# A change to a kernel

A Trainium2 kernel in raw Bass. Each change is traced through the code before it is run; then its result is given, and at the end why.

## The inputs

From the reference program:

~~~python
kernel_name = 'mk_flamingo_gated_d1_seqx_r4_33f162'
~~~

The reference program's inputs, by name, type and shape:

~~~text
x: float32 [4, 512, 512]
ctx_1024: float32 [4, 512, 256]
g_xattn: float32 [1]
g_ffn: float32 [1]
L0_xattn_in_proj_w: float32 [512, 256]
L0_xattn_conv_w: float32 [512, 4]
L0_xattn_conv_b: float32 [512]
L0_xattn_x_proj_w: float32 [48, 512]
L0_xattn_dt_proj_w: float32 [512, 16]
L0_xattn_dt_proj_b: float32 [512]
L0_xattn_A_log: float32 [512, 16]
L0_xattn_D: float32 [512]
L0_ffn_w1: float32 [2048, 512]
L0_ffn_g1: float32 [512]
L0_ffn_w2: float32 [2048, 512]
L0_ffn_g2: float32 [512]
L0_ffn_w3: float32 [512, 2048]
L0_ffn_g3: float32 [2048]
~~~

## The kernel

This version passes the check below. Parts that the changes do not touch are left out, as marked.

~~~python
from contextlib import ExitStack
import numpy as np
import concourse.bass as bass
from concourse import mybir
F32 = mybir.dt.float32
BF16 = mybir.dt.bfloat16
F16 = mybir.dt.float16
F8 = mybir.dt.float8e4
ALU = mybir.AluOpType
ACT = mybir.ActivationFunctionType
AX = mybir.AxisListType
P = 128
B, L, D = 4, 512, 512
DM, NS, DR, DC = 256, 16, 16, 4
H = 2048
ET = D // P
Q = 4
NH = NS // 4
KQ = B * ET
NT = B * L // P
LAG_F, LAG_G, LAG_O = ET, ET + 1, ET + 2
TAIL = KQ - LAG_F
# ... lines 23 to 38 left out
LN_EPS, RMS_EPS = 1e-5, 1e-8
def ring_order():
# ... lines 41 to 44 left out
    for k in range(KQ):
        b, et = divmod(k, ET)
        f, g = k - LAG_F, k - LAG_G
        for q in range(Q):
            s = Q * k + q
            if q == 0:
                if k + AHEAD < KQ:
                    jobs.append(("inproj", k + AHEAD))
                if et == ET - 1 and b + 1 < B:
# ... lines 54 to 63 left out
            if q == 3 and et == 2 and b + 2 < B:
# ... lines 65 to 76 left out
    for ft in range(TAIL, NT):
# ... lines 78 to 89 left out
def flamingo_block(nc, x, ctx_in, g_xattn, g_ffn, in_proj_w, conv_w, conv_b, x_proj_w, dt_proj_w, dt_proj_b,
                   A_log, D_skip, w1, g1, w2, g2, w3, g3, out):
    scratch = nc.dram_tensor("bc_scratch", [B, 2 * NS, L], F32).ap()
    with ExitStack() as ctx:
        def sb(name, shape, dt=F32):
            return ctx.enter_context(nc.sbuf_tensor(name, shape, dt))
        def psum(name, shape, dt=F32):
            return ctx.enter_context(nc.psum_tensor(name, shape, dt))
        def sem(name):
            return ctx.enter_context(nc.semaphore(name))
# ... lines 100 to 104 left out
        w_inT = sb("w_inT", [P, DM // P, D])
        w_xT = sb("w_xT", [P, ET, DR + 2 * NS])
        w_dtT = sb("w_dtT", [DR, D])
# ... lines 108 to 115 left out
        g1b = sb("g1b", [P, D])
        odd_inv = g1b[:, 0:24].rearrange("p (j m) -> p j m", m=3)
        g2b = sb("g2b", [P, D])
        g3b = sb("g3b", [P, H])
        w1T = sb("w1T", [P, ET, H], F8)
        w2T = sb("w2T", [P, ET, H], F8)
        w3T = sb("w3T", [P, H // P, D], F8)
# ... lines 123 to 125 left out
        at = sb("at", [P, 8, 3])
        alpha = sb("alpha", [P, 3])
        at_mask = sb("at_mask", [P, 3], mybir.dt.uint32)
        half_neg = sb("half_neg", [P, 1])
        minus_magic = sb("minus_magic", [P, 1])
        ctxT = sb("ctxT", [P, DM // P, L])
        u = sb("u", [P, UB, L])
        xdbl = sb("xdbl", [DR + 2 * NS, L])
        delta = sb("delta", [P, 2, L])
        dl_rep = sb("dl_rep", [P, 2, L])
        du = sb("du", [P, 2, L])
        relu = sb("relu", [P, L])
        bc_rep = sb("bc_rep", [P, 3, NH, L])
        dA = sb("dA", [P, 2, NH, L])
        hb = sb("hb", [P, 4, NH, L])
        yz = sb("yz", [P, L])
# ... lines 142 to 151 stand in the diff
        fsc = sb("fsc", [P, 4, 3])
        a12 = sb("a12", [P, 2, D])
        am = sb("am", [P, 2])
        aq = sb("aq", [P, 4, 2])
        deq = sb("deq", [P, 4, 2])
        a12T = sb("a12T", [P, 2, ET, P], BF16)
        h = sb("h", [P, H])
        up_sb = sb("up_sb", [P, H])
        h_ss = sb("h_ss", [P, 3])
        h_max = sb("h_max", [P, 2])
        h_sc = sb("h_sc", [P, 6])
        h_deq = sb("h_deq", [P, 1])
        hT = sb("hT", [P, H // P, P], BF16)
        ring = [psum(f"ring{j}", [P, 512]) for j in range(NB)]
        dbu_ps = psum("dbu_ps", [P, 2, L])
        du_ps = psum("du_ps", [P, L])
# ... lines 168 to 176 left out
        ld_xt = [sem(f"ld_xt{j}") for j in range(2)]
# ... lines 178 to 206 left out
        tap_diag = sem("tap_diag")
        skip_mm = sem("skip_mm")
        du_bc = sem("du_bc")
        exp_done = sem("exp_done")
        dbu_done = sem("dbu_done")
        scan_done = sem("scan_done")
        hc_half = sem("hc_half")
        hc_done = sem("hc_done")
        hc_first = sem("hc_first")
        hc_last = sem("hc_last")
        h_last = sem("h_last")
        h_gain_last = sem("h_gain_last")
        a_tail = sem("a_tail")
        sum_done = sem("sum_done")
        yz_done = sem("yz_done")
# ... lines 222 to 232 stand in the diff
        fbias = sem("fbias")
        xn_done = sem("xn_done")
        a_mul = sem("a_mul")
        a_scale = sem("a_scale")
        a_quant = sem("a_quant")
        aT_done = sem("aT_done")
        silu_done = sem("silu_done")
        deq_done = sem("deq_done")
        up_done = sem("up_done")
        h_pool = sem("h_pool")
        h_tail = sem("h_tail")
        hss_done = sem("hss_done")
        h_mul = sem("h_mul")
        h_ms = sem("h_ms")
        h_rstd = sem("h_rstd")
# ... lines 248 to 281 left out
        def low_half(words):
            return words.bitcast(F16).rearrange("p (d half) -> p d half", half=2)[:, :, 0]
        def chunk_src(c):
            m, r = divmod(c, 4)
            if m < 2:
                w = (w1, w2)[m]
                return w[512 * r:512 * (r + 1), :].rearrange("(t p) d -> p t d", p=P)
            return w3[P * r:P * (r + 1), :].rearrange("p (t d) -> p t d", d=512)
        def chunk_buf(j):
            if j % WB == 1:
                return x1[:, 1, :, :]
            return (h, None, up_sb)[j % WB][:, :].rearrange("p (t d) -> p t d", t=4)
        def b_rep(b):
            return bc_rep[:, 2 * b % 3, :, :]
        def c_rep(b):
            return bc_rep[:, (2 * b + 1) % 3, :, :]
        def by_act(ft):
# ... lines 299 to 304 stand in the diff
            rows = h[:, 0:ET * DM] if b == B - 1 else a12[:, :, :].rearrange("p m d -> p (m d)")
            return rows.rearrange("p (t d) -> p t d", d=DM)
        def gained(ft):
            return up_sb[:, :]
        def rows_of(ft):
            if ft <= TAIL:
                return a12[:, :, :]
            j = ft - TAIL - 1
            return dA[:, j // 2, 2 * (j % 2):2 * (j % 2) + 2, :]
        def rows_T(ft):
            if ft <= TAIL:
                return a12T[:, :, :, :]
            return b_rep(B - 1)[:, ft - TAIL - 1, :].bitcast(BF16).rearrange("p (m a b) -> p m a b", m=2, a=ET)
        def whole_chunk(j):
            return chunk_buf(j).rearrange("p t d -> p (t d)")
        def chunk_ld(j):
            return ld_w[j % WB], 16 * (j // WB + 1)
        def wT_dst(c, i):
            m, r = divmod(c, 4)
            if m < 2:
                return (w1T, w2T)[m][:, i, 512 * r:512 * (r + 1)]
            return w3T[:, 4 * i:4 * i + 4, P * r:P * (r + 1)]
# ... lines 327 to 330 left out
        @block.sync
        def _(sp):
            win_nat = hb[:, 0, 0:2, :].rearrange("p a (t d) -> p (a t) d", d=DM)
            sp.dma_start(win_nat, in_proj_w.rearrange("(t p) d -> p t d", p=P)).then_inc(ld_win, 16)
            sp.dma_start(ctx_nat(0), ctx_in[0].rearrange("(t p) d -> p t d", p=P)).then_inc(ld_ctx, 16)
            sp.dma_start(gates[:, 0:1], g_xattn.partition_broadcast(P)).then_inc(ld_gate, 16)
            sp.dma_start(gates[:, 1:2], g_ffn.partition_broadcast(P)).then_inc(ld_gate, 16)
            sp.dma_start(hb[0:DR + 2 * NS, 1, 0, :], x_proj_w).then_inc(ld_wx, 16)
            sp.dma_start(hb[:, 2, 0, 0:ET * DR].rearrange("p (t r) -> p t r", r=DR),
                         dt_proj_w.rearrange("(t p) r -> p t r", p=P)).then_inc(ld_wx, 16)
            sp.dma_start(conv_col[:, :, :], conv_w.rearrange("(t p) c -> p t c", p=P)).then_inc(ld_small, 16)
            with nc.allow_non_contiguous_dma(reason="channel vectors as columns"):
                for col, vec in ((convb_col, conv_b), (dtb_col, dt_proj_b), (d_col, D_skip)):
                    sp.dma_start(col[:, :], vec.rearrange("(t p) -> p t", p=P)).then_inc(ld_small, 16)
                for lo in range(4):
# ... lines 346 to 351 stand in the diff
                sp.wait_ge(sc_out, 16 * (b + 1))
                if b >= 2:
                    sp.wait_ge(hc_done, 16 * (b - 1))
                for lo in range(4):
                    sp.dma_start(b_rep(b)[32 * lo:32 * lo + 32, :, :],
                                 scratch[b, NH * lo:NH * (lo + 1), :].partition_broadcast(32))\
                      .then_inc(ld_b[b % 2], 16)
            def load_c(b):
                if b >= 1:
                    sp.wait_ge(dbu_done, 32 * b)
                for lo in range(4):
                    sp.dma_start(c_rep(b)[32 * lo:32 * lo + 32, :, :],
                                 scratch[b, NS + NH * lo:NS + NH * (lo + 1), :].partition_broadcast(32))\
                      .then_inc(ld_c, 16)
            def bcast_delta(s):
                k, q = divmod(s, Q)
                if q == 0 or s == 1:
                    sp.wait_ge(delta_done, k + 1)
                if s >= 2:
                    sp.wait_ge(exp_done, 2 * (s - 1))
                for lo in range(4):
                    sp.dma_start(dl_rep[32 * lo:32 * lo + 32, s % 2, :], delta[32 * q:32 * q + 32, k % 2, :])\
                      .then_inc(ld_dl[s % 2], 16)
            def load_x1(b):
                if b == 1:
                    filled(sp, ("wT", WCH - WB + 1, 3))
                sp.dma_start(x1[:, b, :, :], x[b].rearrange("(t p) d -> p t d", p=P)).then_inc(ld_x1[b], 16)
            def reload_x1(ft):
                b, t = divmod(ft, ET)
                sp.wait_ge(st_out[b % XB], 16 * (ET * (b // XB - 1) + t + 1))
                sp.dma_start(x1[:, b % XB, t, :], x[b, P * t:P * (t + 1), :]).then_inc(ld_x1[b % XB], 16)
            def load_xt(k):
                b, et = divmod(k, ET)
                if k >= 2:
                    sp.wait_ge(yz_done, k - 1)
                sp.dma_start(xt[:, k % 2, :], x[b, P * et:P * (et + 1), :]).then_inc(ld_xt[k % 2], 16)
            def load_chunk(j):
                if WB <= j < WCH + WB:
                    sp.wait_ge(w_abs, j - WB + 1)
                if j >= WCH + WB:
                    filled(sp, ("wT", j - WCH - WB, 3))
                sp.dma_start(chunk_buf(j), chunk_src(j % WCH)).then_inc(chunk_ld(j)[0], 16)
            def store_out(ft):
                b, t = divmod(ft, ET)
                sp.wait_ge(o_done, ft + 1)
                sp.dma_start(out[b, P * t:P * (t + 1), :], x1[:, b % XB, t, :]).then_inc(st_out[b % XB], 16)
            sp.wait_ge(ctxT_done, 2)
            sp.dma_start(ctx_nat(1), ctx_in[1].rearrange("(t p) d -> p t d", p=P)).then_inc(ld_ctx, 16)
# ... lines 400 to 403 left out
            load_chunk(0)
            for k in range(KQ):
                b, et = divmod(k, ET)
                for q in range(Q):
                    s = Q * k + q
                    if q == 2 and 1 <= k and k + 1 < KQ:
                        load_xt(k + 1)
                    if s + 2 < Q * KQ:
                        bcast_delta(s + 2)
                    if s in (0, 1):
                        load_chunk(s + 1)
                    if s == 2:
                        load_xt(1)
                        load_x1(0)
                    if 13 <= s < 16:
# ... lines 419 to 424 stand in the diff
                    if s == 1 or s == Q * (LAG_G + 1) + 2:
                        nb = 2 if s == 1 else 3
                        sp.wait_ge(ctxT_done, 2 * nb)
                        if nb == 3:
                            sp.wait_ge(hss_done, 4)
                            sp.wait_ge(h_mul, 4)
                        sp.dma_start(ctx_nat(nb), ctx_in[nb].rearrange("(t p) d -> p t d", p=P))\
                          .then_inc(ld_ctx, 16)
                    if q == 0 and k >= LAG_O and k + 2 < NT:
                        reload_x1(k + 2)
                    if q == 3 and k >= LAG_G:
                        store_out(k - LAG_G)
                    for c in abs_chunks(s):
                        load_chunk(c + WB)
                    if TERN_AT < s <= TERN_AT + WCH - WB:
                        load_chunk(s - TERN_AT - 1 + WCH + WB)
                    if et == ET - 1 and b + 1 < B:
# ... lines 442 to 447 left out
            for b in range(min(B, XB)):
                uses = len(range(b, B, XB))
                sp.wait_ge(st_out[b], 16 * ET * uses)
        @block.gpsimd
        def _(pool):
            g = nc.gpsimd
            n = [0]
            def link(ins):
                n[0] += 1
                ins.then_inc(pool_seq, 1)
                pool.wait_ge(pool_seq, n[0])
            link(g.memset(ident[:, :], 0.0))
            g.affine_select(out=ident[:, :], in_=ident[:, :], compare_op=ALU.not_equal, fill=1.0, base=0,
                            pattern=[[-1, P]], channel_multiplier=1).then_inc(masks, 1)
            link(g.memset(ident16[:, :], 0.0))
            g.affine_select(out=ident16[:, :], in_=ident16[:, :], compare_op=ALU.not_equal, fill=1.0, base=0,
                            pattern=[[-1, P]], channel_multiplier=1).then_inc(ident16_done, 1)
            link(g.memset(sel_q[:, :], 0.0))
            sel = sel_q[:, :].rearrange("p (a e) -> p a e", e=32)
            for q in range(Q):
                ins = g.affine_select(out=sel, in_=sel, compare_op=ALU.not_equal, fill=1.0, base=-32 * q,
                                      pattern=[[0, 4], [-1, 32]], channel_multiplier=1)
                if q < Q - 1:
                    link(ins)
# ... lines 472 to 474 left out
            link(g.memset(sel_s[:, :], 0.0))
            for lo in range(4):
                link(g.affine_select(out=sel_s[:, :], in_=sel_s[:, :], compare_op=ALU.not_equal, fill=1.0,
                                     base=-32 * lo, pattern=[[-1, 32]], channel_multiplier=1))
            for j in range(8):
                link(g.memset(odd_inv[:, j, :], 1.0 / (2 * j + 3)))
            g.memset(ones[:, :], 1.0).then_inc(masks, 1)
            g.memset(half_neg[:, :], -0.5).then_inc(masks, 1)
            g.memset(minus_magic[:, :], -MAGIC).then_inc(masks, 1)
            def mul_du(k):
                pool.wait_ge(sp_log1p, k + 1)
                g.tensor_tensor(delta[:, k % 2, :], delta[:, k % 2, :], relu[:, :], ALU.add)\
# ... lines 487 to 501 left out
            def h_gain(ft, i):
# ... lines 503 to 508 left out
                g.tensor_tensor(gained(ft)[:, half], hidden(ft)[:, half], g3b[:, half], ALU.mult).then_inc(h_mul, 1)
# ... lines 510 to 514 left out
            def hidden_rstd(ft):
                pool.wait_ge(h_ms, ft + 1)
                g.tensor_tensor(h_sc[:, 1:2], h_sc[:, 0:1], half_neg[:, :], ALU.pow).then_inc(h_rstd, 1)
            def row_rstd(ft):
                pool.wait_ge(fvar, ft + 1)
                g.tensor_tensor(fsc[:, ft % 4, 1:2], fsc[:, ft % 4, 0:1], half_neg[:, :], ALU.pow).then_inc(frstd, 1)
            def times_c(s):
                if s % Q == 3 and s // Q >= LAG_F:
                    for half, done in ((0, hc_half), (1, hc_done)):
                        pool.wait_ge(scan_done, 2 * s + half + 1)
                        if half:
                            pool.wait_ge(hc_half, s // Q - LAG_F + 1)
                        part = hb[:, s % 4, 2 * half:2 * half + 2, :]
                        g.tensor_tensor(part, part, c_rep(s // 16)[:, 2 * half:2 * half + 2, :], ALU.mult).then_inc(done, 1)
                    return
                pool.wait_ge(scan_done, 2 * (s + 1))
                if s % 16 == 0:
                    pool.wait_ge(ld_c, 64 * (s // 16 + 1))
                g.tensor_tensor(hb[:, s % 4, :, :], hb[:, s % 4, :, :], c_rep(s // 16), ALU.mult)\
                 .then_inc(hc_done, 1)
            def diag_taps(m):
                if m == AHEAD + 1:
                    pool.wait_ge(ld_small, 64)
                else:
                    filled(pool, ("conv", m - 1))
                g.tensor_tensor(diag_w[:, :, :], ident[:, :].unsqueeze(1).to_broadcast([P, DC, P]),
                                conv_col[:, m % ET, :].unsqueeze(2).to_broadcast([P, DC, P]), ALU.mult).then_inc(tap_diag, 1)
            def first_half_c():
                s = Q * KQ - 1
# ... lines 544 to 552 stand in the diff
                    pool.wait_ge(w_inv_done, 1)
                g.tensor_scalar(whole_chunk(c), whole_chunk(c), w_inv[:, c // 4:c // 4 + 1], MAGIC,
                                ALU.mult, ALU.add).then_inc(w_tern, 1)
            def alpha_small():
                pool.wait_ge(w_mean, 1)
                link(g.tensor_tensor(at[:, 4, :], wm[:, :], wm[:, :], ALU.mult))
                link(g.tensor_tensor(at[:, 1, :], at[:, 4, :], odd_inv[:, 7, :], ALU.mult))
                for j in range(6, -1, -1):
                    link(g.tensor_tensor(at[:, 1, :], at[:, 1, :], odd_inv[:, j, :], ALU.add))
# ... lines 562 to 567 stand in the diff
                    s = Q * k + q
                    if s >= 1:
                        times_c(s - 1)
                    if TERN_AT <= s < TERN_AT + WCH:
                        tern(s - TERN_AT)
                    if s == TERN_AT:
                        alpha_small()
                    if q == 0 and gt >= 0:
                        times_up(gt, 0)
                        times_up(gt, 1)
                        if f % ET:
                            row_rstd(f)
                        h_gain(gt, 0)
                        h_gain(gt, 1)
                    if q == 2 and k + 1 + AHEAD < KQ:
                        diag_taps(k + 1 + AHEAD)
                    if q == 1:
                        if gt >= 0:
# ... lines 586 to 592 stand in the diff
                            mul_gains(f)
            first_half_c()
            times_up(TAIL - 1, 0)
            h_gain(TAIL - 1, 0)
            row_rstd(TAIL)
            row_rstd(TAIL + 1)
            pool.wait_ge(a_tail, 2)
            times_up(TAIL - 1, 1)
            row_rstd(TAIL + 2)
            h_gain(TAIL - 1, 1)
            row_rstd(TAIL + 3)
            hidden_rstd(TAIL - 1)
            mul_gains(TAIL + 1)
            for ft in range(TAIL, NT):
                if ft + 2 < NT:
                    mul_gains(ft + 2)
# ... lines 609 to 613 left out
        def _(act):
# ... lines 615 to 620 left out
            def copy_out(job, dst, src, done):
                filled(act, job)
                a.activation(dst, src, ACT.Copy).then_inc(done, 1)
# ... lines 624 to 631 left out
            def tap(m):
# ... lines 633 to 638 left out
                    act.wait_ge(skip_mm, m - UB + 1)
                if m > AHEAD:
                    a.activation(u[:, m % UB, :], bank(("inproj", m))[:, :], ACT.Copy).then_inc(tap_done, 1)
                    return
                a.activation(u[:, m % UB, :], bank(("inproj", m))[:, :], ACT.Identity, bias=convb_col[:, et:et + 1],
                             scale=conv_col[:, et, DC - 1:DC]).then_inc(tap_done, 1)
            def conv_evac(m):
                filled(act, ("conv", m))
                a.activation(u[:, m % UB, :], bank(("conv", m))[:, :], ACT.Identity, bias=convb_col[:, m % ET:m % ET + 1])\
                 .then_inc(conv_done, 1)
            def silu_u(m):
                act.wait_ge(conv_done, m + 1)
                a.activation(u[:, m % UB, :], u[:, m % UB, :], ACT.Silu).then_inc(u_done, 1)
            def row_stats(ft):
                n_sum = row_sums(ft)
                row = x1[:, (ft // ET) % XB, ft % ET, :]
# ... lines 655 to 684 stand in the diff
                if b >= 1:
                    act.wait_ge(sc_out, 16 * b)
                a.activation(xdbl[:, :], bank(job)[0:DR + 2 * NS, :], ACT.Copy).then_inc(xdbl_done, 1)
            def a_link(ins):
                n[0] += 1
                ins.then_inc(act_seq, 1)
                act.wait_ge(act_seq, n[0])
            def softplus(k):
                et, kk = k % ET, k % 2
                job = ("dt", k)
                if k >= 2:
                    act.wait_ge(ld_dl[0], 64 * (2 * (k - 1) - 1))
                    act.wait_ge(ld_dl[1], 64 * 2 * (k - 1))
                    act.wait_ge(du_done, k - 1)
                if k >= 1:
                    act.wait_ge(delta_done, k)
                filled(act, job)
                bias = dtb_col[:, et:et + 1]
                a.activation(delta[:, kk, :], bank(job)[:, :], ACT.Abs, bias=bias).then_inc(act_seq, 1)
                n[0] += 1
                a.activation(relu[:, :], bank(job)[:, :], ACT.Relu, bias=bias).then_inc(sp_relu, 1)
                act.wait_ge(act_seq, n[0])
                a_link(a.activation(delta[:, kk, :], delta[:, kk, :], ACT.Exp, scale=-1.0))
                a.activation(bank(job)[:, :], delta[:, kk, :], ACT.Copy, bias=1.0).then_inc(sp_w, 1)
# ... lines 709 to 715 left out
            def exps(s, halves=range(2)):
# ... lines 717 to 726 left out
                for half in halves:
                    for i in (2 * half, 2 * half + 1):
                        ins = a.activation(dA[:, s % 2, i, 1:L], dl[:, 1:L], ACT.Exp,
                                           scale=a_neg[:, s % 16, i:i + 1])
                    ins.then_inc(exp_done, 1)
            def gate_silu(ft, c):
# ... lines 733 to 737 left out
                a.activation(hidden(ft)[:, 512 * c:512 * c + 512], bank(job)[:, :], ACT.Silu,
                             scale=deq[:, ft % 4, 0:1]).then_inc(silu_done, 1)
            def scale_up(ft, c):
# ... lines 741 to 744 left out
                a.activation(up_sb[:, 512 * c:512 * c + 512], bank(job)[:, :], ACT.Copy,
                             scale=deq[:, ft % 4, 1:2]).then_inc(up_done, 1)
            def normalise(ft):
# ... lines 748 to 752 left out
                a.activation(rows_of(ft)[:, 1, :], x1[:, (ft // ET) % XB, ft % ET, :], ACT.Identity,
                             bias=fsc[:, ft % 4, 2:3], scale=fsc[:, ft % 4, 1:2]).then_inc(xn_done, 1)
            def quant(ft):
                act.wait_ge(a_scale, ft + 1)
                for i in range(2):
                    row = rows_of(ft)[:, i, :]
                    a.activation(row, row, ACT.Copy, bias=QMAGIC, scale=aq[:, ft % 4, i:i + 1]).then_inc(a_quant, 1)
# ... lines 760 to 772 left out
            def quant_hidden(ft, halves=range(2)):
                act.wait_ge(h_scale, ft + 1)
                for i in halves:
                    half = gained(ft)[:, H // 2 * i:H // 2 * (i + 1)]
                    a.activation(half, half, ACT.Copy, bias=QMAGIC, scale=h_sc[:, 4:5]).then_inc(h_quant, 1)
            def evac_aT(ft):
# ... lines 779 to 781 left out
                a.activation(rows_T(ft).rearrange("p m a b -> p (m a b)"), bank16(("aT", ft)), ACT.Copy,
                             bias=-OFFSET16).then_inc(aT_done, 1)
            def square_sum(ft, i):
# ... lines 785 to 793 left out
                a.activation(squares, hidden(ft)[:, H // 2 * i:H // 2 * (i + 1)], ACT.Square,
                             accum_out=h_ss[:, i:i + 1]).then_inc(hss_done, 1)
            def evac_hT(ft, halves):
                for j in halves:
                    job = ("hT", ft, j)
                    filled(act, job)
                    a.activation(hT[:, 8 * j:8 * j + 8, :].rearrange("p a b -> p (a b)"), bank16(job), ACT.Copy, bias=-OFFSET16)\
                     .then_inc(hT_act if j else hT_dve, 1)
            for k in range(KQ):
                b, et = divmod(k, ET)
                f, g = k - LAG_F, k - LAG_G
                for q in range(Q):
# ... lines 806 to 811 left out
                    if q == 3 and f >= 0 and by_act(f + 1):
# ... lines 813 to 815 left out
                    if q == 0 and g >= 0:
# ... lines 817 to 822 left out
                        if et == ET - 1 and b + 1 < B:
                            xproj_evac(b + 1)
                    elif q == 1 and f < 0:
                        softplus(k + 1)
                        exps(s + 1)
                    elif s + 1 < Q * KQ:
                        exps(s + 1)
                    if q == 0 and g < 0:
                        tap(k + AHEAD)
                        if et == ET - 1 and b + 1 < B:
                            xproj_evac(b + 1)
                    if q == 1:
                        if f >= 0 and k + 1 < KQ:
                            softplus(k + 1)
                        if k >= 1 and k + AHEAD < KQ:
# ... lines 838 to 845 stand in the diff
                        quant(f)
                    if q == 3 and et == 2 and b + 2 < B:
# ... lines 848 to 853 stand in the diff
                             .then_inc(wT_done, 1)
                    if q == 3:
                        silu_z(k)
                        if k == 0:
                            silu_u(ET)
                        if k + AHEAD < KQ:
                            silu_u(k + AHEAD)
                        if f >= 0:
                            for c in range(4):
                                if k == KQ - 1 and c == 3:
                                    normalise(TAIL)
                                gate_silu(f, c)
                                scale_up(f, c)
                        if k + 1 < KQ:
                            a.preload_act_table_set(EXP_LN)
                    for c in abs_chunks(s):
                        act.wait_ge(*chunk_ld(c))
                        a.activation(chunk_buf(c), chunk_buf(c), ACT.Abs, accum_out=wsum[:, c:c + 1])\
# ... lines 872 to 901 left out
        def _(dve):
            v = nc.vector
            n = [0]
            def mark(ins):
                n[0] += 1
                ins.then_inc(dve_seq, 1)
                return n[0]
            def after(count):
                dve.wait_ge(dve_seq, count)
            def link(ins):
                after(mark(ins))
            def conv_tap(m, shift):
                et = m % ET
                dve.wait_ge(tap_done, m + 1)
                filled(dve, ("inproj", m))
                dst = u[:, m % UB, shift:L]
# ... lines 918 to 933 stand in the diff
                v.scalar_tensor_tensor(w_ps[:, :], w_ps[:, :], -1.0, delta[:, k % 2, :],
                                       ALU.add, ALU.subtract).then_inc(sp_corr, 1)
            def log1p(k):
                dve.wait_ge(sp_corr, k + 1)
                v.scalar_tensor_tensor(delta[:, k % 2, :], bank(("dt", k))[:, :], -1.0, work[:, :],
                                       ALU.mult, ALU.add).then_inc(sp_log1p, 1)
            lost_digits(0)
            log1p(0)
            dve.wait_ge(sp_log1p, 1)
            v.tensor_tensor(delta[:, 0, :], delta[:, 0, :], relu[:, :], ALU.add).then_inc(delta_done, 1)
# ... lines 944 to 949 stand in the diff
                    dve.wait_ge(du_bc, s + 1)
                    if s % 16 == 0:
                        dve.wait_ge(ld_b[b % 2], 64 * (b // 2 + 1))
                if s + half >= 1:
                    dve.wait_ge(scan_done, 2 * s + half)
                v.tensor_tensor(dbu_ps[:, :, :], du_ps[:, :].unsqueeze(1).to_broadcast([P, 2, L]),
                                b_rep(b)[:, 2 * half:2 * half + 2, :], ALU.mult).then_inc(dbu_done, 1)
            def scan(s, half):
                dve.wait_ge(exp_done, 2 * s + half + 1)
                if half == 0 and s >= 4:
                    dve.wait_ge(sum_done, (s - 4) // 2 + 1)
                dve.wait_ge(dbu_done, 2 * s + half + 1)
                v.tensor_tensor_scan(hb[:, s % 4, 2 * half:2 * half + 2, :].rearrange("p a l -> p (a l)"),
                                     dA[:, s % 2, 2 * half:2 * half + 2, :].rearrange("p a l -> p (a l)"),
                                     dbu_ps[:, :, :].rearrange("p a l -> p (a l)"), 0.0,
                                     ALU.mult, ALU.add).then_inc(scan_done, 1)
            def evac_magic(job, dst, signal):
                filled(dve, job)
                v.tensor_scalar(dst, bank16(job), -OFFSET16, None, ALU.add).then_inc(signal, 1)
# ... lines 969 to 974 left out
            def add_scan(k):
# ... lines 976 to 983 left out
                v.scalar_tensor_tensor(dst, bank(job)[:, :].rearrange("p (t e) -> p t e", e=P),
                                       gates[:, 0:1], dst, ALU.mult, ALU.add).then_inc(x1_done, 1)
            def row_stats(ft):
                if ft % ET == 0:
                    dve.wait_ge(x1_done, ET * (ft // ET + 1))
                return v.bn_stats(fst[:, :], x1[:, (ft // ET) % XB, ft % ET, :])
            def row_aggr(ft):
                return v.bn_aggr(fmv[:, ft % 4, :], fst[:, :])
            def row_var(ft):
                if ft >= 4:
                    dve.wait_ge(xn_done, ft - 3)
                if by_act(ft):
                    dve.wait_ge(row_square, row_sums(ft))
                v.tensor_scalar(fsc[:, ft % 4, 0:1], fmv[:, ft % 4, 1:2],
                                (1.0 + RMS_EPS) / D if by_act(ft) else 1.0 + RMS_EPS, RMS_EPS * LN_EPS,
                                ALU.mult, ALU.add).then_inc(fvar, 1)
            def row_bias(ft):
                dve.wait_ge(frstd, ft + 1)
                v.tensor_scalar(fsc[:, ft % 4, 2:3], fmv[:, ft % 4, 0:1], fsc[:, ft % 4, 1:2],
                                1.0 if by_act(ft) else -1.0, ALU.mult, ALU.mult).then_inc(fbias, 1)
            def quant_scales(ft):
# ... lines 1005 to 1008 left out
                link(v.tensor_reduce(am[:, :], rows_of(ft), AX.X, ALU.max, apply_absolute_value=True))
                v.tensor_scalar(am[:, 0:1], am[:, 0:1], 1e-4, 1.0 / 127.0, ALU.max, ALU.mult)
                link(v.tensor_scalar(am[:, 1:2], am[:, 1:2], 1e-4, 1.0 / 127.0, ALU.max, ALU.mult))
# ... lines 1012 to 1026 left out
            def last_times_c():
                s = Q * KQ - 1
                dve.wait_ge(scan_done, 2 * (s + 1))
                dve.wait_ge(ld_c, 64 * B)
                v.tensor_tensor(hb[:, s % 4, 2:4, :], hb[:, s % 4, 2:4, :], c_rep(B - 1)[:, 2:4, :], ALU.mult).then_inc(hc_last, 1)
            def weight_scales():
                dve.wait_ge(w_abs, WCH)
                v.tensor_reduce(at[:, 7, :], wsum[:, :].rearrange("p (m c) -> p m c", c=4), AX.X, ALU.add)\
                 .then_inc(w_tot, 1)
                filled(dve, ("wsum", 0))
                v.tensor_scalar(wm[:, :], bank(("wsum", 0))[:, 0:3], 1.0 / (H * D), None, ALU.mult).then_inc(w_mean, 1)
                dve.wait_ge(w_mean, 1)
                link(v.tensor_scalar(at[:, 0, :], wm[:, :], RMS_EPS, None, ALU.add))
                link(v.tensor_scalar(at[:, 1, :], at[:, 0, :], 2 * ARTANH_HALF, None, ALU.mult))
                v.reciprocal(w_inv[:, :], at[:, 1, :]).then_inc(w_inv_done, 1)
                link(v.tensor_scalar(at[:, 2, :], wm[:, :], -1.0, 1.0, ALU.mult, ALU.add))
                link(v.reciprocal(at[:, 3, :], at[:, 2, :]))
                v.scalar_tensor_tensor(at[:, 5, :], wm[:, :], 1.0, at[:, 3, :], ALU.add, ALU.mult).then_inc(w_scale, 1)
            def alpha_large():
                link(v.tensor_scalar(at_mask[:, :], wm[:, :], 0.25, None, ALU.is_ge))
                dve.wait_ge(at_ln, 1)
                dve.wait_ge(at_series, 1)
                link(v.tensor_scalar(at[:, 7, :], at[:, 6, :], 0.5, None, ALU.mult))
                link(v.copy_predicated(alpha[:, :], at_mask[:, :], at[:, 7, :]))
                dve.wait_ge(gate_done, 1)
                link(v.tensor_tensor(alpha[:, 2:3], alpha[:, 2:3], gates[:, 1:2], ALU.mult))
            def gated_y(k):
                dve.wait_ge(sum_done, 2 * (k + 1))
                dve.wait_ge(z_done, k + 1)
                if k >= 1:
                    filled(dve, ("yzT", k - 1))
                v.tensor_tensor(yz[:, :], y_ps[:, :], xt[:, k % 2, :], ALU.mult).then_inc(yz_done, 1)
            def output(ft):
# ... lines 1060 to 1063 left out
                v.scalar_tensor_tensor(dst, bank(job)[:, :], h_deq[:, :], dst, ALU.mult, ALU.add).then_inc(o_done, 1)
            def hidden_deq(ft):
                if ft >= 1:
                    dve.wait_ge(o_done, ft)
                link(v.tensor_scalar(h_deq[:, :], h_sc[:, 3:4], alpha[:, 2:3], 1.0 / 127.0, ALU.mult, ALU.mult))
            def square_total(ft):
                dve.wait_ge(hss_done, 2 * (ft + 1))
                return mark(v.tensor_scalar(h_ss[:, 2:3], h_ss[:, 0:1], h_ss[:, 1:2], None, ALU.add))
            def mean_square(ft):
                v.tensor_scalar(h_sc[:, 0:1], h_ss[:, 2:3], 1.0 / H, RMS_EPS, ALU.mult, ALU.add).then_inc(h_ms, 1)
            def hidden_max(ft, i):
# ... lines 1075 to 1078 left out
                return mark(v.tensor_reduce(h_max[:, i:i + 1], gained(ft)[:, H // 2 * i:H // 2 * (i + 1)], AX.X, ALU.max,
                                            apply_absolute_value=True))
            def last_gain():
                half = slice(H // 2, H)
                dve.wait_ge(h_tail, 4 * (NT - TAIL))
                filled(dve, ("hT", NT - 2, 1))
                v.tensor_tensor(gained(NT - 1)[:, half], hidden(NT - 1)[:, half], g3b[:, H // 2:H], ALU.mult).then_inc(h_gain_last, 1)
            def quant_last():
                half = gained(NT - 1)[:, H // 2:H]
                dve.wait_ge(h_scale, NT)
                v.tensor_scalar(half, half, h_sc[:, 4:5], QMAGIC, ALU.mult, ALU.add).then_inc(h_last, 1)
            def hidden_scales(ft):
                link(v.tensor_scalar(h_sc[:, 2:3], h_max[:, 0:1], h_max[:, 1:2], None, ALU.max))
                dve.wait_ge(h_rstd, ft + 1)
                link(v.tensor_scalar(h_sc[:, 3:4], h_sc[:, 2:3], h_sc[:, 1:2], 1e-4, ALU.mult, ALU.max))
                link(v.reciprocal(h_sc[:, 5:6], h_sc[:, 3:4]))
                v.tensor_scalar(h_sc[:, 4:5], h_sc[:, 5:6], h_sc[:, 1:2], 127.0, ALU.mult, ALU.mult)\
# ... lines 1096 to 1113 stand in the diff
                conv_tap(m, 3).then_inc(conv_done, 1)
            for k in range(KQ):
                b, et = divmod(k, ET)
                f, g = k - LAG_F, k - LAG_G
                for q in range(Q):
                    s = Q * k + q
                    add_input(s, 0)
                    if q == 1:
                        if k == 0:
                            convolve(AHEAD)
                    if q == 2:
                        if f >= 0 and f % ET == 0:
                            row_bias(f)
                    scan(s, 0)
                    add_input(s, 1)
                    if q == 3 and g >= 0:
                        output(g)
                    if q == 1 and g >= 0:
                        ss = square_total(g)
                        hidden_max(g, 0)
                        after(ss)
                        mean_square(g)
                        top = hidden_max(g, 1)
                    if q == 0 and f >= 0 and f % ET:
                        row_var(f)
                    if q == 1 and f >= 0 and f % ET:
                        row_bias(f)
# ... lines 1141 to 1147 stand in the diff
                        weight_scales()
                    if s == ALPHA_AT:
                        alpha_large()
                    scan(s, 1)
# ... lines 1152 to 1173 stand in the diff
                        if f >= 0 and f % ET == 0:
                            link(row_stats(f))
                            link(row_aggr(f))
                            row_var(f)
                        if k == 0:
                            for shift in (1, 2):
                                link(conv_tap(ET, shift))
                            conv_tap(ET, 3).then_inc(conv_done, 1)
                    if q == 2:
                        if f >= 0:
                            dequant_scales(f)
                        if g >= 0:
                            hidden_deq(g)
            def rows(ft):
                link(row_stats(ft))
                link(row_aggr(ft))
                row_var(ft)
            def hidden_row_scales(ft):
                if ft == TAIL - 1:
                    hidden_max(ft, 0)
                after(square_total(ft))
                mean_square(ft)
                after(hidden_max(ft, 1))
# ... lines 1197 to 1233 left out
        def _(pe):
# ... lines 1235 to 1318 left out
            def gate_up(ft, c, s_next=None):
# ... lines 1320 to 1322 left out
                for m, (name, w) in enumerate((("gate", w1T), ("up", w2T))):
# ... lines 1324 to 1364 left out
            def keep_clock(job, ft, count):
                dst, done = take(job)
                for t in range(count):
                    mm(dst[:, :], rows_T(ft)[:, t % 2, t // 2 % ET, :], w1T[:, t % ET, 0:512], start=True, stop=True)
                return dst, done
            def transpose_yz(k):
                f = k + 1 - LAG_F
# ... lines 1372 to 1387 left out
            def down(ft, s_next=None):
# ... lines 1389 to 1395 left out
                for t in range(H // P):
# ... lines 1397 to 1400 left out
                    ins = mm(dst[:, :], hT[:, t, :], w3T[:, t, :], start=(t == 0), stop=(t == H // P - 1))
                ins.then_inc(done, 1)
            for k in range(KQ):
                b, et = divmod(k, ET)
                f, g = k - LAG_F, k - LAG_G
                for q in range(Q):
                    s = Q * k + q
                    if q == 0:
# ... lines 1409 to 1413 left out
                        if et == ET - 1 and b + 1 < B:
# ... lines 1415 to 1437 left out
                    if q == 3 and et == 2 and b + 2 < B:
# ... lines 1439 to 1489 left out
~~~

## The check

Each version is built for the chip and then run in the instruction-level simulator with its race detector on. The run must end, and the outputs must be finite and agree with the reference within bounds. A version can fail by a data race, a semaphore race, a deadlock, NaN or inf, wrong values, a read of memory that it has not written, or a refusal by the build. The simulator fills memory that was never written with NaN and refuses most reads of bytes that still belong to an earlier tile. The race detector takes semaphore waits and drains, with what follows from them, as order. Queue order serves between TensorE's matmuls and transposes, except in the row-tile case below; on another engine it does not order a compute instruction's write after an earlier compute instruction's read, whatever the distance. It also counts as data races, when nothing orders them, two engines on one PSUM bank and 32-partition quadrant, reads included; two matmuls from different row tiles of one tiling mode into one bank and quadrant; and two Pool instructions in which different Q7 cores both read or both write the same 16 partitions, the cores being counted from each operand's start partition. A wait on an engine's compute instruction covers its earlier compute instructions. Most reads of SBUF or PSUM bytes last written under another tensor's name are refused, padding included.

## Change 1, to the kernel above

~~~diff
--- before.py
+++ after.py
@@ -142,10 +142,11 @@
         work = sb("work", [P, L])
         squares = work[:, :].bitcast(BF16)
         xt = sb("xt", [P, 2, L])
-        zst = sb("zst", [P, 6])
-        zmv = sb("zmv", [P, 2])
+        zst = sb("zst", [P, KQ, 6])
+        zmv = sb("zmv", [P, KQ, 2])
+        z_scale = sb("z_scale", [P, KQ])
+        z_bias = sb("z_bias", [P, KQ])
         z_junk = sb("z_junk", [P, D], BF16)
-        zsc = sb("zsc", [P, 2, 3])
         x1 = sb("x1", [P, XB, ET, D])
         fst = sb("fst", [P, 6])
         fmv = sb("fmv", [P, 4, 2])
@@ -222,11 +223,10 @@
         x1_done = sem("x1_done")
         row_mean = sem("row_mean")
         row_square = sem("row_square")
-        z_mean = sem("z_mean")
-        z_square = sem("z_square")
-        zvar = sem("zvar")
-        zrstd = sem("zrstd")
-        zbias = sem("zbias")
+        ld_z = [sem(f"ld_z{b}") for b in range(B)]
+        z_read = sem("z_read")
+        z_stats = sem("z_stats")
+        z_scaled = sem("z_scaled")
         z_done = sem("z_done")
         fvar = sem("fvar")
         frstd = sem("frstd")
@@ -299,6 +299,11 @@
             return ft < TAIL and ft % ET
         def row_sums(ft):
             return ft - ft // ET
+        def z_rows(b):
+            if b == B - 1:
+                return g3b[:, :].rearrange("p (t d) -> p t d", d=D)
+            words = (w1T, w2T, w3T)[b][:, :, :].rearrange("p a h -> p (a h)").bitcast(F32)
+            return words.rearrange("p (t d) -> p t d", d=D)
         def hidden(ft):
             return h[:, :] if ft < TAIL else hb[:, ft - TAIL, :, :].rearrange("p a l -> p (a l)")
         def ctx_nat(b):
@@ -346,6 +351,8 @@
                     sp.dma_start(a_neg[32 * lo:32 * lo + 32, :, :],
                                  A_log.rearrange("(k e) n -> e k n", e=32)[:, :, NH * lo:NH * (lo + 1)])\
                       .then_inc(ld_alog, 16)
+            for b in range(B):
+                sp.dma_start(z_rows(b), x[b].rearrange("(t p) d -> p t d", p=P)).then_inc(ld_z[b], 16)
             def load_b(b):
                 sp.wait_ge(xdbl_done, b + 1)
                 sp.dma_start(scratch[b], xdbl[DR:DR + 2 * NS, :]).then_inc(sc_out, 16)
@@ -419,6 +426,8 @@
                         g, dst = ((g1, g1b), (g2, g2b), (g3, g3b))[s - 13]
                         if s == 13:
                             sp.wait_ge(at_series, 1)
+                        if s == 15:
+                            sp.wait_ge(z_read, KQ)
                         sp.dma_start(dst[:, :], g.partition_broadcast(P)).then_inc(ld_g, 16)
                     if q == 0 and et == 0 and b >= 1:
                         load_c(b)
@@ -544,9 +553,12 @@
                 pool.wait_ge(scan_done, 2 * s + 1)
                 g.tensor_tensor(hb[:, s % 4, 0:2, :], hb[:, s % 4, 0:2, :], c_rep(B - 1)[:, 0:2, :], ALU.mult)\
                  .then_inc(hc_first, 1)
-            def z_rstd(k):
-                pool.wait_ge(zvar, k + 1)
-                g.tensor_tensor(zsc[:, k % 2, 1:2], zsc[:, k % 2, 0:1], half_neg[:, :], ALU.pow).then_inc(zrstd, 1)
+            def z_affine():
+                pool.wait_ge(z_stats, KQ)
+                link(g.tensor_scalar(z_bias[:, :], zmv[:, :, 0], -1.0, 0.0, ALU.mult, ALU.add))
+                link(g.tensor_scalar(z_scale[:, :], zmv[:, :, 1], LN_EPS, 1.0, ALU.add, ALU.mult))
+                link(g.tensor_tensor(z_scale[:, :], z_scale[:, :], half_neg[:, :].to_broadcast([P, KQ]), ALU.pow))
+                g.tensor_tensor(z_bias[:, :], z_bias[:, :], z_scale[:, :], ALU.mult).then_inc(z_scaled, 1)
             def tern(c):
                 pool.wait_ge(*chunk_ld(WCH + c))
                 if c == 0:
@@ -562,6 +574,7 @@
                     link(g.tensor_tensor(at[:, 1, :], at[:, 1, :], at[:, 4, :], ALU.mult))
                 link(g.tensor_tensor(at[:, 1, :], at[:, 1, :], ones[:, 0:3], ALU.add))
                 g.tensor_tensor(alpha[:, :], at[:, 1, :], wm[:, :], ALU.mult).then_inc(at_series, 1)
+            z_affine()
             for k in range(KQ):
                 f, gt = k - LAG_F, k - LAG_G
                 for q in range(Q):
@@ -586,7 +599,6 @@
                             hidden_rstd(gt)
                         if k + 1 < KQ:
                             mul_du(k + 1)
-                        z_rstd(k)
                         if f >= 0 and f % ET == 0:
                             row_rstd(f)
                         if f >= 0:
@@ -655,30 +667,17 @@
                 act.wait_ge(x1_done, ET * (ft // ET + 1))
                 if ft >= ET:
                     act.wait_ge(fbias, ft - ET + 1)
-                act.wait_ge(z_square, ft)
                 if n_sum > 1:
                     act.wait_ge(row_square, n_sum - 1)
                 a.activation(z_junk[:, :], row, ACT.Copy, scale=-1.0 / D, accum_out=fmv[:, ft % 4, 0:1]).then_inc(row_mean, 1)
                 act.wait_ge(row_mean, n_sum)
                 a.activation(z_junk[:, :], row, ACT.Square, bias=fmv[:, ft % 4, 0:1], accum_out=fmv[:, ft % 4, 1:2])\
                  .then_inc(row_square, 1)
-            def z_stats(k):
-                n_sum = k - LAG_F + 1
-                if n_sum > 2:
-                    act.wait_ge(row_square, row_sums(n_sum - 1 if by_act(n_sum - 1) else n_sum - 2))
+            def silu_z(k):
+                act.wait_ge(z_scaled, 1)
                 act.wait_ge(ld_xt[k % 2], 16 * (k // 2 + 1))
-                act.wait_ge(zbias, k)
-                act.wait_ge(zvar, k)
-                if n_sum > 1:
-                    act.wait_ge(z_square, n_sum - 1)
-                a.activation(z_junk[:, :], xt[:, k % 2, :], ACT.Copy, scale=-1.0 / D, accum_out=zmv[:, 0:1]).then_inc(z_mean, 1)
-                act.wait_ge(z_mean, n_sum)
-                a.activation(z_junk[:, :], xt[:, k % 2, :], ACT.Square, bias=zmv[:, 0:1], accum_out=zmv[:, 1:2])\
-                 .then_inc(z_square, 1)
-            def silu_z(k):
-                act.wait_ge(zbias, k + 1)
-                a.activation(xt[:, k % 2, :], xt[:, k % 2, :], ACT.Silu, bias=zsc[:, k % 2, 2:3],
-                             scale=zsc[:, k % 2, 1:2]).then_inc(z_done, 1)
+                a.activation(xt[:, k % 2, :], xt[:, k % 2, :], ACT.Silu, bias=z_bias[:, k:k + 1],
+                             scale=z_scale[:, k:k + 1]).then_inc(z_done, 1)
             def xproj_evac(b):
                 job = ("xproj", b)
                 filled(act, job)
@@ -838,8 +837,6 @@
                             conv_evac(k + AHEAD)
                         if f >= 0 and f % ET:
                             normalise(f)
-                        if f >= 0:
-                            z_stats(k)
                         if g >= 0:
                             quant_hidden(g)
                     if q == 2 and f >= 0:
@@ -848,6 +845,8 @@
                         ctx_evac(b + 2)
                     if TERN_AT < s <= TERN_AT + WCH:
                         c = s - TERN_AT - 1
+                        if c == 0:
+                            act.wait_ge(z_read, KQ)
                         for i in range(4):
                             filled(act, ("wT", c, i))
                             a.activation(wT_dst(c, i), wT_src(c, i), ACT.Sign, bias=minus_magic[:, :], saturate=False)\
@@ -918,16 +917,26 @@
                 return v.scalar_tensor_tensor(dst, bank(("inproj", m))[:, 0:L - shift],
                                               conv_col[:, et, DC - 1 - shift:DC - shift], dst,
                                               ALU.mult, ALU.add)
+            def z_row_stats(b):
+                dve.wait_ge(ld_z[b], 16)
+                for t in range(ET):
+                    v.bn_stats(zst[:, ET * b + t, :], z_rows(b)[:, t, :]).then_inc(z_read, 1)
+                dve.wait_ge(z_read, ET * (b + 1))
+                for k in range(ET * b, ET * (b + 1)):
+                    v.bn_aggr(zmv[:, k, :], zst[:, k, :]).then_inc(z_stats, 1)
             dve.wait_ge(masks, 1)
             dve.wait_ge(ld_small, 64)
             for et in range(ET):
                 v.tensor_scalar(diag_d[:, et, :], ident[:, :], d_col[:, et:et + 1], None, ALU.mult).then_inc(diag_done, 1)
             dve.wait_ge(a_done, 1)
             v.tensor_scalar(a_neg[:, :, :], a_neg[:, :, :], -1.0, None, ALU.mult).then_inc(a_done, 1)
+            z_row_stats(0)
             for et in range(ET):
                 for shift in (1, 2):
                     link(conv_tap(et, shift))
                 conv_tap(et, 3).then_inc(conv_done, 1)
+            z_row_stats(1)
+            z_row_stats(2)
             def lost_digits(k):
                 dve.wait_ge(sp_log, k + 1)
                 w_ps = bank(("dt", k))
@@ -944,6 +953,7 @@
             dve.wait_ge(delta_done, 1)
             dve.wait_ge(u_done, 1)
             v.tensor_tensor(du[:, 0, :], delta[:, 0, :], u[:, 0, :], ALU.mult).then_inc(du_done, 1)
+            z_row_stats(3)
             def add_input(s, half):
                 b = s // 16
                 if half == 0:
@@ -1096,18 +1106,6 @@
                  .then_inc(h_scale, 1)
             def evac_hT(ft):
                 evac_magic(("hT", ft, 0), hT[:, 0:8, :].rearrange("p a b -> p (a b)"), hT_dve)
-            def z_var(k):
-                if k >= 2:
-                    dve.wait_ge(z_done, k - 1)
-                if k < LAG_F:
-                    v.tensor_scalar(zsc[:, k % 2, 0:1], zmv[:, 1:2], LN_EPS, None, ALU.add).then_inc(zvar, 1)
-                    return
-                dve.wait_ge(z_square, k - LAG_F + 1)
-                v.tensor_scalar(zsc[:, k % 2, 0:1], zmv[:, 1:2], 1.0 / D, LN_EPS, ALU.mult, ALU.add).then_inc(zvar, 1)
-            def z_bias(k):
-                dve.wait_ge(zrstd, k + 1)
-                v.tensor_scalar(zsc[:, k % 2, 2:3], zmv[:, 0:1], zsc[:, k % 2, 1:2], -1.0 if k < LAG_F else 1.0,
-                                ALU.mult, ALU.mult).then_inc(zbias, 1)
             def convolve(m):
                 link(conv_tap(m, 1))
                 link(conv_tap(m, 2))
@@ -1141,7 +1139,6 @@
                     if q == 1 and k >= 1:
                         gated_y(k - 1)
                     if q == 2:
-                        z_bias(k)
                         if f >= 0:
                             quant_scales(f)
                     if s == TERN_AT - 1:
@@ -1152,22 +1149,13 @@
                     if q == 1:
                         if f >= 0 and k + 1 < KQ:
                             lost_digits(k + 1)
-                        if f < 0:
-                            dve.wait_ge(ld_xt[k % 2], 16 * (k // 2 + 1))
-                            st = mark(v.bn_stats(zst[:, :], xt[:, k % 2, :]))
                         if f >= 0 and k + 1 < KQ:
                             log1p(k + 1)
                         if g >= 0:
                             after(top)
                             hidden_scales(g)
-                        if f < 0:
-                            after(st)
-                            st = mark(v.bn_aggr(zmv[:, :], zst[:, :]))
                         if k >= 1:
                             add_scan(k - 1)
-                        if f < 0:
-                            after(st)
-                        z_var(k)
                         if f < 0:
                             lost_digits(k + 1)
                             log1p(k + 1)
~~~

### Trace

1. Hunks in order.
- Tensors: `zst` and `zmv` grow to 16 slots. `z_scale` and `z_bias` ([P,16]) are new, and `zsc` goes.
- Semaphores: five z ones go; `ld_z[0..3]`, `z_read`, `z_stats` and `z_scaled` come.
- `z_rows(b)`: staging in `w1T`, `w2T`, `w3T` (b = 0..2) and `g3b` (b = 3).
- SP: four early loads of x, and a `z_read` wait before the `g3` load.
- Pool: `z_affine()` before the main loop; `z_rstd` goes.
- ACT: `row_stats` loses its `z_square` wait; `z_stats(k)` goes; `silu_z` takes columns of `z_bias` and `z_scale`; a `z_read` wait precedes the first `wT_dst` write.
- DVE: `z_row_stats(0..3)` in the prologue; `z_var`, `z_bias` and the bn pair on `xt` leave the loop.

2. Shapes. `w1T` is [P,4,2048] in one-byte elements: 8192 bytes, or 2048 fp32, or [P,4,512]. `w3T` is [P,16,512], also 8192 bytes. `g3b` is 2048 fp32. Each matches `x[b].rearrange("(t p) d -> p t d", p=P)` with t = 4, d = 512. Row k = 4b+t holds `x[b, 128t+p]`, the same rows `load_xt(k)` fetches. The bytes are written and read under the same tensor name. Closed.

3. Space. Growth is 360+120+64+64-24 = 584 bytes per partition. UB and several tensors are left out, so the total cannot be formed. Semaphores change by +7-5 = +2; that total is left out as well.

4. Who else touches the staging bytes? The printed writers of `w1T`, `w2T`, `w3T` are the loads and ACT's `wT_dst`. The first ACT write is at c = 0, after `act.wait_ge(z_read, KQ)`, and ACT executes that wait once for all later chunks. `z_read` reaches 16 only when the last `bn_stats` of b = 3 completes, and DVE had passed every `ld_z[b]` wait by then, so loads and reads both precede the overwrite. `g3b` is refilled at s = 15 after `sp.wait_ge(z_read, KQ)`. The `odd_inv` memsets lie in `g1b`, which is not staging. Closed.

5. DVE statistics. For b = 0 `dve.wait_ge(ld_z[0], 16)` precedes four `bn_stats` into `zst` slots 0..3, bringing `z_read` to 4. `dve.wait_ge(z_read, 4)` then precedes `bn_aggr` into `zmv` slots 0..3. For b = 3 the wait is 16, slots 12..15. Slots never repeat, so no WAR or WAW arises. Each `ld_z[b]` has one DMA, so its 16 means all data landed. `z_read` and `z_stats` are incremented by DVE alone, so no foreign increment can meet a wait. The row length of 512 is what `fst` already takes. Closed.

6. Pool arithmetic. After `pool.wait_ge(z_stats, KQ)`: `z_bias` = -mean, linked; `z_scale` = (var+eps)*1, linked; `pow` with `half_neg` broadcast to [P,16], linked; then the product, which signals `z_scaled`. Is the `half_neg` memset ordered before `pow`? It carries only `.then_inc(masks, 1)`. The Trainium skill's GPSIMD page warns that successive Pool instructions are no barrier between cores. Here a `link` wait on the later `z_bias` instruction stands before `pow`, and a wait on an instruction covers the engine's earlier ones. All operands start at partition 0, in SBUF, at fp32, so cores keep their own partitions. Closed.

7. Values. Old branch k < 4: `zmv` mean times rstd times -1, variance plus LN_EPS. The later branch held -mean and a sum divided by D, the same quantity. The new bias -mean*rstd and scale rstd agree for all k.

8. Can the Pool wait close a cycle? Pool stops before s = 0 until `z_row_stats(3)`. Before it DVE needs `masks`, `ld_small`, `a_done`, `tap_done`, `sp_log`, `sp_corr`, `u_done` and the loads. The Pool setup increments (`masks`, identities, selectors) all stand before `z_affine`. DVE itself makes `delta` and `du` for k = 0, so `mul_du` is not needed: the first call is `mul_du(1)` at q = 1. The first `diag_taps` is for AHEAD+1, inside the loop, while DVE makes the prologue convolutions. `softplus(0)` needs the x_proj result, fed by convolutions 0..3, which precede `z_row_stats(1)`. The SP loads carry no wait of their own. The ACT and PE prologue lines are partly left out; the printed part shows no edge back to Pool's loop. Closed on the printed lines.

9. `silu_z(k)`. It waits `z_scaled` 1, then `ld_xt[k % 2]` at 16*(k//2+1). k = 0: 16; k = 5: 48 on slot 1; k = 15: 128. The load for k+1 is issued at q = 2 of block k; for k = 1 it waits `yz_done` 1, which `gated_y(0)` gives at q = 1. At most one load per parity is in flight, because `load_xt(k)` waits `yz_done` k-1, the reader of k-2. The in-place write is read by `gated_y(k)` after `z_done` k+1. Closed.

10. `z_junk`. With `z_stats(k)` gone only `row_stats` writes it. For ft = 1, 2, 3, 5 `row_sums` gives 1, 2, 3, 4. The Copy waits `row_square` n-1, and the Square waits `row_mean` n. Every WAW is ordered. `fmv` reuse keeps its `fbias` wait. Closed.

11. Orders the removed waits also carried. DVE lost `zrstd`, `z_done` and `z_square`, and for k < 4 its `ld_xt` and `after(st)` waits. Its `gated_y(k-1)` still waits `z_done` k. `hidden_scales` keeps `h_rstd`, `row_var` keeps `xn_done` and `row_square`, `scan` keeps `sum_done`.
ACT lost `zvar` and `zbias`, and its own waits on `z_mean`, `z_square` and, in `z_stats(k)`, `row_square`. Is `h_ss` overwritten early by the next `square_sum`? `quant_hidden(g)` waits `h_scale` g+1, after `square_total(g)` on DVE. `softplus` keeps `delta_done` and `du_done`, which order `delta` and `relu`. `work` is protected for DVE by `sp_log1p`.
Pool lost `zvar`. `hidden_rstd(g)` writes `h_sc[:, 1:2]` after `h_ms` g+1, which follows `hidden_scales(g-1)` on DVE. `row_rstd` follows `fvar`, itself after `xn_done`.

12. Are four-slot reuses at risk? `fsc` is guarded by `xn_done`. The wait lines of `quant_scales`, `dequant_scales`, `gate_silu`, `scale_up`, `h_gain` and `mul_gains` are left out. Whether one of those leaned on a removed wait cannot be read here; no printed access is left unordered.

13. Names. `z_stats` and `z_bias` change from functions to a semaphore and a tensor. The printed calls `z_stats(k)`, `z_bias(k)`, `z_var(k)` and `z_rstd(k)` are all removed. In `z_row_stats` DVE reads fp32 rows from SBUF, a legal operand.

14. Weighing. The riskiest new access is the staging of x in the weight buffers and `g3b`; it closes with `act.wait_ge(z_read, KQ)` and `sp.wait_ge(z_read, KQ)`. The early Pool wait closes because DVE's prologue needs nothing from Pool's loop. What remains is unseen waits that leaned on removed ones, and the unseen space total. The version is expected to pass.

Verdict before the run: it passes the check (chance of passing: 79 in 100).

### Result

The version passed the check. It also gave the right result on a Trainium2 chip.

## Why change 1 passed

A near version failed with a semaphore race:

~~~text
SemaphoreRace: DVE (I-2982) waits for semaphore $166 ld_z >= 16, which can be met by SP (I-66) (incremented it to 16) and also by SP (I-69) (incremented it to 64): on hardware the wait may pass after either.
~~~

From that version to this one:

~~~diff
--- before.py
+++ after.py
@@ -224,5 +224,5 @@
         row_mean = sem("row_mean")
         row_square = sem("row_square")
-        ld_z = sem("ld_z")
+        ld_z = [sem(f"ld_z{b}") for b in range(B)]
         z_read = sem("z_read")
         z_stats = sem("z_stats")
@@ -353,5 +353,5 @@
                       .then_inc(ld_alog, 16)
             for b in range(B):
-                sp.dma_start(z_rows(b), x[b].rearrange("(t p) d -> p t d", p=P)).then_inc(ld_z, 16)
+                sp.dma_start(z_rows(b), x[b].rearrange("(t p) d -> p t d", p=P)).then_inc(ld_z[b], 16)
             def load_b(b):
                 sp.wait_ge(xdbl_done, b + 1)
@@ -919,5 +919,5 @@
                                               ALU.mult, ALU.add)
             def z_row_stats(b):
-                dve.wait_ge(ld_z, 16 * (b + 1))
+                dve.wait_ge(ld_z[b], 16)
                 for t in range(ET):
                     v.bn_stats(zst[:, ET * b + t, :], z_rows(b)[:, t, :]).then_inc(z_read, 1)
~~~

The easiest place to break was the four early loads of `x`. SP issues them one after another with no wait between, `for b in range(B): sp.dma_start(z_rows(b), ...)`, so all four can be in flight together. In the near version they shared one `ld_z`, and DVE waited `16 * (b + 1)`. The message says that the wait for 16 can be met by I-66 (to 16) and by I-69 (to 64). Those are likely the loads for b = 0 and b = 3.

The deciding rule is on the Trainium skill's DMA page: a load's 16 is made of increments that finish independently, so when DMAs in flight share a semaphore, a later one's early increments can fill an earlier one's count. `bn_stats` could then read rows that have not landed.

This version gives each load its own counter, `.then_inc(ld_z[b], 16)`, and `dve.wait_ge(ld_z[b], 16)` needs that load's whole count.

The staging bytes are held until read: `act.wait_ge(z_read, KQ)` precedes the first `wT_dst` write, and `sp.wait_ge(z_read, KQ)` precedes the `g3` refill. `z_read` reaches 16 only after all sixteen `bn_stats`. The near version differs in none of these lines, so its run tests only the semaphore split.

The trace in hindsight. Step 5 decided it: "Each `ld_z[b]` has one DMA, so its 16 means all data landed." The near run confirms that this is what mattered, though the step did not say what a shared counter would do. Step 4 closed the reuse of the weight buffers and `g3b` correctly.

Steps 8, 11 and 12 rested partly on left-out ACT, PE and DVE lines, among them the claim that `work` is protected by `sp_log1p`, and step 3 could not total the space or the semaphores. The simulator's pass settles that the build accepts the version, that it ends, and that its detector found no race. The right result on the chip comes from its own run.

To carry over. When several DMA loads are issued without waits between them and waited for one by one, check that each has its own semaphore, because a partial shared count does not say which load has landed. When they are staged in buffers filled later, check that each later writer waits for the last staged read.
